# A change to a kernel

A Trainium2 kernel in raw Bass. Each change is traced through the code before it is run; then its result is given, and at the end why.

## The inputs

From the reference program:

~~~python
kernel_name = 'mk_flamingo_gated_d2_seqx_r4_04c359'
~~~

The reference program's inputs, by name, type and shape:

~~~text
x: float32 [16, 100, 256]
ctx_1024: float32 [16, 361, 256]
mask_Bx1x1xS2_ff0: float32 [16, 1, 1, 361]
g_xattn: float32 [2]
g_ffn: float32 [2]
L0_xattn_Wq: float32 [256, 1024]
L0_xattn_bq: float32 [1024]
L0_xattn_Wk: float32 [256, 1024]
L0_xattn_bk: float32 [1024]
L0_xattn_Wv: float32 [256, 1024]
L0_xattn_bv: float32 [1024]
L0_xattn_Wo: float32 [1024, 256]
L0_xattn_bo: float32 [256]
L0_xattn_ln_gamma: float32 [256]
L0_xattn_ln_beta: float32 [256]
L0_ffn_router_w: float32 [8, 256]
L0_ffn_router_b: float32 [8]
L0_ffn_lang_w: float32 [4, 256]
L0_ffn_lang_b: float32 [4]
L0_ffn_w1: float32 [8, 256, 1024]
L0_ffn_b1: float32 [8, 1024]
L0_ffn_w2: float32 [8, 1024, 256]
L0_ffn_b2: float32 [8, 256]
L1_xattn_Wq: float32 [256, 256]
L1_xattn_bq: float32 [256]
L1_xattn_Wk: float32 [256, 256]
L1_xattn_bk: float32 [256]
L1_xattn_Wv: float32 [256, 256]
L1_xattn_bv: float32 [256]
L1_xattn_Wo: float32 [256, 256]
L1_xattn_bo: float32 [256]
L1_ffn_gate_w: float32 [8, 256]
L1_ffn_up_w: float32 [8, 256, 256]
L1_ffn_up_b: float32 [8, 256]
L1_ffn_down_w: float32 [8, 256, 256]
L1_ffn_down_b: float32 [8, 256]
L1_ffn_sh_up_w: float32 [256, 256]
L1_ffn_sh_up_b: float32 [256]
L1_ffn_sh_down_w: float32 [256, 256]
L1_ffn_sh_down_b: float32 [256]
~~~

## The kernel

This version passes the check below. Parts that the changes do not touch are left out, as marked.

~~~python
from contextlib import ExitStack
import concourse.bass as bass
from concourse import mybir
F32 = mybir.dt.float32
F32R = mybir.dt.float32r
U32 = mybir.dt.uint32
ALU = mybir.AluOpType
ACT = mybir.ActivationFunctionType
AX = mybir.AxisListType
P = 128
B, S, D = 16, 100, 256
NTOK = B * S
SC = 361
H = 16
DC = D // P
# ... lines 16 to 22 left out
E = 8
HID0, HID1 = 1024, 256
HC0, HC1 = HID0 // P, HID1 // P
TC = 400
NTC = NTOK // TC
BPC = TC // S
LN_EPS = 1e-5
# ... lines 30 to 40 left out
def wait(eng, sem, value):
    if isinstance(value, int) and value <= 0:
        return
    eng.wait_ge(sem, value)
# ... lines 45 to 48 left out
    for sem, value in waits:
# ... lines 50 to 56 left out
def allocate_persistent(nc, ctx, t):
    def sb(name, shape, dt=F32):
        return ctx.enter_context(nc.sbuf_tensor(name, shape, dt))
    t.x = sb("x_rows", [S, B, D])
    t.xT = [sb(f"xnormT_{k}", [P, DC, NTOK], F32R) for k in ("hi", "lo")]
    t.ident = sb("identity", [P, P])
# ... lines 63 to 66 left out
    t.tanh_g = sb("tanh_g", [S, 4])
    t.minus_half = sb("minus_half", [S, B])
    t.mv0 = sb("mean_var0", [S, B, 2])
    t.rstd0 = sb("rstd0", [S, B])
    t.xn = sb("xnorm_rows", [S, D])
def prepare(nc, t, dram, inputs):
    with ExitStack() as ctx:
        def sem(name):
            return ctx.enter_context(nc.semaphore(name))
# ... lines 76 to 79 left out
        turned, high_ready, low_ready = sem("pre_turned"), sem("pre_high"), sem("pre_low")
        stats_ready, ident_ready = sem("pre_stats_ready"), sem("pre_ident_ready")
        weights_low, q_low = sem("pre_weights_low"), sem("pre_q_low")
        stats = ctx.enter_context(nc.sbuf_tensor("pre_stats", [S, B, 6], F32))
        var_eps = ctx.enter_context(nc.sbuf_tensor("pre_var_eps", [S, B], F32))
        xn = [ctx.enter_context(nc.sbuf_tensor(f"pre_xn{k}", [S, D], F32)) for k in range(4)]
        ps = [ctx.enter_context(nc.psum_tensor(f"pre_ps{k}", [P, DC, S], F32)) for k in range(4)]
# ... lines 87 to 90 left out
        def _(sp):
# ... lines 92 to 100 left out
            sp.wait_ge(inputs.rows_in, 64)
        @block.gpsimd
        def _(pool):
            pool.memset(t.ident[:], 0.0).then_inc(pool_own, 1)
            pool.memset(t.minus_half[:], -0.5).then_inc(pool_own, 1)
# ... lines 106 to 120 left out
        def _(act):
            act.wait_ge(g_in, 32)
            act.activation(t.tanh_g[:], t.gate_rows[:], ACT.Tanh).then_inc(act_own, 1)
# ... lines 124 to 131 left out
            for b in range(B):
# ... lines 133 to 136 left out
                act.wait_ge(turned, b + 1)
                act.copy(t.xT[0][:, :, b * S:(b + 1) * S], ps[b % 4][:]).then_inc(high_ready, 1)
        @block.vector
        def _(dve):
            for k in range(2):
                dve.wait_ge(x_in[k], 16)
                for b in range(k * HALF, (k + 1) * HALF):
                    dve.bn_stats(stats[:, b, :], t.x[:, b, :]).then_inc(dve_own, 1)
# ... lines 145 to 148 left out
            for b in range(B + 2):
# ... lines 150 to 152 left out
                if b < B:
                    if b >= 4:
                        dve.wait_ge(turned, b - 3)
                    dve.tensor_scalar(xn[b % 4][:], t.x[:, b, :], t.mv0[:, b, 0:1], t.rstd0[:, b:b + 1],
                                      ALU.subtract, ALU.mult).then_inc(xn_ready, 1)
                if b >= 2:
                    c = b - 2
                    dve.wait_ge(high_ready, c + 1)
                    cols = slice(c * S, (c + 1) * S)
                    dve.tensor_tensor(t.xT[1][:, :, cols], ps[c % 4][:], t.xT[0][:, :, cols].bitcast(F32),
                                      ALU.subtract).then_inc(low_ready, 1)
            inputs.split_low(dve, "q", q_low)
        @block.tensor
        def _(pe):
            pe.wait_ge(ident_ready, 1)
            for b in range(B):
# ... lines 169 to 173 left out
                ins.then_inc(turned, 1)
LAG_T, LAG_V = 2, 3
RING = 3
PAIRS = B // 2
class Job:
    def __init__(self, part, kind, batch, args, step):
        self.part, self.kind, self.batch, self.args, self.step = part, kind, batch, args, step
# ... lines 181 to 217 left out
    if odd and h in (1, 3):
# ... lines 219 to 222 left out
class Plan:
    def __init__(self, side_jobs, prologue, act_kinds, dve_kinds):
        self.kinds = {"act": act_kinds, "dve": dve_kinds}
        self.jobs, count = [], {"all": 0, "act": 0, "dve": 0}
        for part in PARTS:
            if part == "last":
                for key in count:
                    count[key] += (PAIRS - 3) * self.per[key]
            before = dict(count)
            for where, (kind, batch, args) in self._listed(part, side_jobs, prologue):
                job = Job(part, kind, batch, args, where)
                job.n, job.n_act, job.n_dve = count["all"], count["act"], count["dve"]
                count["all"] += 1
                count["act"] += kind in act_kinds
                count["dve"] += kind in dve_kinds
                self.jobs.append(job)
            if part == "middle":
                self.per = {key: count[key] - before[key] for key in count}
                assert self.per["all"] % RING == 0
# ... lines 242 to 258 left out
    def before(self, job, far=RING):
# ... lines 260 to 268 left out
class AttentionInputs:
    def __init__(self, nc, ctx, t, dram, layer):
        L0 = layer == 0
        n = f"a{layer}_"
        nch = CH0 if L0 else DC
        width = nch * P
        def sb(name, shape, dt=F32):
            return ctx.enter_context(nc.sbuf_tensor(n + name, shape, dt))
        def parts(name, shape):
            return [sb(f"{name}_{k}", shape, F32R) for k in ("hi", "lo")]
        def sem(name):
            return ctx.enter_context(nc.semaphore(n + name))
        self.nc, self.t, self.dram, self.n = nc, t, dram, n
        self.L0, self.nch, self.width, self.pre = L0, nch, width, f"L{layer}_xattn_"
        self.wq, self.wk, self.wv = (parts(w, [P, DC, width]) for w in ("wq", "wk", "wv"))
        self.wo = parts("wo", [P, nch, D])
        self.ctx_raw = sb("ctx_raw", [P, DC, SC])
        self.cT = [parts(f"ctxT{k}", [P, DC, CW]) for k in range(2)]
        self.bv_rows, self.bo_rows = sb("bv_rows", [S, width]), sb("bo_rows", [S, D])
        if L0:
            self.gamma, self.beta = sb("gamma_rows", [S, D]), sb("beta_rows", [S, D])
        self.w_in = {k: sem(f"w{k}_loaded") for k in "kqvo"}
        self.w_high, self.rows_in = sem("weights_high"), sem("rows_loaded")
        self.ctx_in, self.ctx_high, self.ctx_low = sem("ctx_loaded"), sem("ctx_high"), sem("ctx_low")
        self.scale = {"k": 1.0, "q": DK0 ** -0.5 if L0 else -(DK1 ** -0.5), "v": 1.0, "o": 1.0}
        self.parts = {"k": self.wk, "q": self.wq, "v": self.wv, "o": self.wo}
# ... lines 295 to 297 left out
    def load(self, sp):
# ... lines 299 to 305 left out
        sp.dma_start(self.bo_rows[:], self.dram[self.pre + "bo"].to_broadcast([S, D])).then_inc(self.rows_in, 16)
# ... lines 307 to 311 left out
    def split_context_high(self, act):
        act.wait_ge(self.ctx_in, 16)
        act.copy(self.cT[0][0][:, :, 0:SC], self.ctx_raw[:]).then_inc(self.ctx_high, 1)
    def split_context_low(self, pool):
        pool.wait_ge(self.ctx_high, 1)
        pool.tensor_tensor(self.cT[0][1][:, :, 0:SC], self.ctx_raw[:], self.cT[0][0][:, :, 0:SC].bitcast(F32),
                           ALU.subtract).then_inc(self.ctx_low, 1)
# ... lines 319 to 331 left out
def attention(nc, t, dram, layer, inputs):
# ... lines 333 to 349 left out
    with ExitStack() as ctx:
        def sb(name, shape, dt=F32):
            return ctx.enter_context(nc.sbuf_tensor(n + name, shape, dt))
        def ps(name):
            return ctx.enter_context(nc.psum_tensor(n + name, [P, 512], F32))
        def parts(name, shape):
            return [sb(f"{name}_{k}", shape, F32R) for k in ("hi", "lo")]
        def sem(name):
            return ctx.enter_context(nc.semaphore(n + name))
# ... lines 359 to 370 left out
        stats = sb("bn_stats", [S, 2, 6])
        mv = sb("mean_var", [S, 2, 2])
        var_eps = sb("var_eps", [S, 2])
        rstd = sb("rstd", [S, 2])
# ... lines 375 to 396 left out
        turned, av = sem("probs_turned"), sem("values_done")
# ... lines 398 to 423 left out
        def steps(name):
            if name == "prologue":
                return []
            return [(local, h) for local in range(1 if name == "tail" else 2) for h in range(H)]
# ... lines 428 to 441 left out
        def _(sp):
            def load_context(b):
                wait(sp, ctx_high, b)
                wait(sp, ctx_low, b)
# ... lines 446 to 448 left out
            def load_mask(b, k):
                wait(sp, mask_ready, b - 1)
# ... lines 451 to 462 left out
        def _(pe):
            def job(name, pair, j):
                b = 2 * pair + j.batch
                bank, old = r_ps[j.n % RING], plan.before(j)
# ... lines 467 to 483 left out
                elif j.kind == "Q":
                    c, half = j.args
                    m = 2 * S if half is None else S
                    cols = xcols(b + (half or 0), m)
# ... lines 488 to 509 left out
            def scores_of(name, pair, local, h):
# ... lines 511 to 519 left out
                wait(pe, exped if L0 else neg_max, g - 1)
# ... lines 521 to 528 left out
            def turn(name, pair, local, h):
# ... lines 530 to 536 left out
                ins.then_inc(turned, 1)
            def values(name, pair, local, h):
                pe.wait_ge(*copied_at(pair, local, h))
                if h % hpo == 0:
                    wait(pe, o_scaled, o_per * (2 * pair + local) + h // hpo)
# ... lines 542 to 565 left out
        def _(pool):
# ... lines 567 to 582 left out
            if L0:
                pool.tensor_scalar(gamma[:], gamma[:], t.tanh_g[:, 0:1], None, ALU.mult).then_inc(scaled, 1)
                pool.tensor_scalar(beta[:], beta[:], t.tanh_g[:, 0:1], None, ALU.mult).then_inc(scaled, 1)
                pool.wait_ge(scaled, 2)
            base = 0 if L0 else 3
            def split_low(b, k):
                pool.wait_ge(ctx_high, b + 1)
                pool.tensor_tensor(cT[k][1][:, :, 0:SC], ctx_raw[:], cT[k][0][:, :, 0:SC].bitcast(F32),
                                   ALU.subtract).then_inc(ctx_low, 1)
            def inverse_root(k, stats_sem, out_sem, b, links):
                wait_apart(pool, (stats_sem, b + 1))
                pool.tensor_scalar(var_eps[:, k:k + 1], mv[:, k, 1:2], LN_EPS, None, ALU.add).then_inc(pool_chain, 1)
                pool.wait_ge(pool_chain, links + 1)
                pool.tensor_tensor(rstd[:, k:k + 1], var_eps[:, k:k + 1], t.minus_half[:, 0:1],
                                   ALU.pow).then_inc(out_sem, 1)
            def add_bv(pair, local, half):
                cols = slice(half * 512, half * 512 + 512) if L0 else slice(0, width)
                pool.wait_ge(o_scaled, o_per * (2 * pair + local) + half + 1)
                pool.tensor_tensor(o_rows[:, cols], o_rows[:, cols], bv_rows[:, cols], ALU.add).then_inc(o_biased, 1)
            def mask_queries(pair, local):
                for c in range(nch):
                    pool.wait_ge(q_parts, nch * pair + c + 1)
                    wait(pool, scores, G(pair, local, 0) - H)
# ... lines 606 to 612 left out
            def enlarge_mask(b, k, loads):
                wait_apart(pool, (mask_in[k], 16 * loads), (neg_max, H * (b - 1)))
                pool.tensor_scalar(mask_big[k][:], mask_rows[k][:], 1e9, None, ALU.mult).then_inc(mask_ready, 1)
            def part(name, pair):
# ... lines 617 to 623 left out
                for local, h in steps(name):
# ... lines 625 to 628 left out
                    if L0 and h == 6 and p is not None:
                        pool.wait_ge(base_norm, p + 1)
                        pool.tensor_tensor(xn_bo[:], xn_bo[:], bo_rows[:], ALU.add).then_inc(base_ready, 1)
# ... lines 632 to 635 left out
                    if L0 and h == 11 and p is not None:
                        pool.wait_ge(z_ready, p + 1)
                        pool.tensor_tensor(z[:], z[:], gamma[:], ALU.mult).then_inc(pool_chain, 1)
                        pool.wait_ge(pool_chain, base + 4 * p + 2)
                        pool.tensor_tensor(z[:], z[:], beta[:], ALU.add).then_inc(pool_chain, 1)
                        pool.wait_ge(pool_chain, base + 4 * p + 3)
                        pool.tensor_tensor(brow(p), brow(p), z[:], ALU.add).then_inc(x_ready, 1)
# ... lines 643 to 655 left out
        def _(act):
            biases = {"K": t.bias[:, slice(*span(f"bk{layer}"))], "Q": t.bq0s if L0 else t.bq1s}
            def split_high(b, k):
# ... lines 659 to 661 left out
                act.copy(cT[k][0][:, :, 0:SC], ctx_raw[:]).then_inc(ctx_high, 1)
            def probabilities(name, pair, local, h):
                g = G(pair, local, h)
                act.wait_ge(neg_max, g + 1)
                wait(act, turned, g - 3)
# ... lines 667 to 673 left out
            def copy_turned(pair, local, h):
                g = G(pair, local, h)
                act.wait_ge(turned, g + 1)
                wait(act, av, g - 3)
                act.copy(pT[h % 4][:], t_ps[h % 2][0:KR, 0:KT * S].rearrange("k (t s) -> k t s", s=S))\
                   .then_inc(copied[1], 1)
            def read(name, pair, j):
# ... lines 681 to 683 left out
                bank = r_ps[j.n % RING]
# ... lines 685 to 689 left out
                elif j.kind == "Q":
# ... lines 691 to 693 left out
                    if not L0:
                        wait(act, q_parts, nch * (pair + int(j.batch == 2) - 1) + c + 1)
# ... lines 696 to 726 left out
        def _(dve):
# ... lines 728 to 732 left out
            def maximum(name, pair, local, h):
                g = G(pair, local, h)
                if L0:
                    dve.wait_ge(scores, g + 1)
                    wait(dve, exped, g - 3)
# ... lines 738 to 745 left out
            def copy_turned(pair, local, h):
                g = G(pair, local, h)
                dve.wait_ge(turned, g + 1)
                wait(dve, av, g - 3)
                dve.tensor_copy(pT[h % 4][:], t_ps[h % 2][0:KR, 0:KT * S].rearrange("k (t s) -> k t s", s=S))\
                   .then_inc(copied[0], 1)
            def scale_o(pair, local, half):
                m, b = hpo, 2 * pair + local
                dve.wait_ge(av, H * b + hpo * (half + 1))
                wait(dve, o_scaled, o_per * b + half)
# ... lines 756 to 760 left out
                dve.tensor_tensor(to, o[:, :, 0:dv], row_inv[:, 0:m, None].to_broadcast([S, m, dv]),
                                  ALU.mult).then_inc(o_scaled, 1)
            def read(name, pair, j):
                b = 2 * pair + j.batch
                bank = r_ps[j.n % RING]
                if j.kind == "Q" and not L0:
# ... lines 767 to 769 left out
                    wait(dve, q_masked, 2 * nch * (pair + int(j.batch == 2)))
                    dve.tensor_copy(q_part[0][:, c, :], q_flat[:, c, :]).then_inc(q_high, 1)
                    dve.wait_ge(q_high, k + 1)
                    dve.tensor_tensor(q_part[1][:, c, :], q_flat[:, c, :], q_part[0][:, c, :].bitcast(F32),
                                      ALU.subtract).then_inc(q_parts, 1)
# ... lines 775 to 800 left out
                elif j.kind == "OP":
# ... lines 802 to 806 left out
                    if not L0:
                        dve.scalar_tensor_tensor(out=brow(b), in0=y[:], scalar=t.tanh_g[:, 1:2], in1=brow(b),
                                                 op0=ALU.mult, op1=ALU.add).then_inc(x_ready, 1)
# ... lines 810 to 815 left out
            def mean_var(k, rows, b, at, out):
                link(dve.bn_stats(stats[:, k, :], rows), b, at)
                dve.bn_aggr(mv[:, k, :], stats[:, k, :]).then_inc(out, 1)
            def part(name, pair):
# ... lines 820 to 823 left out
                for local, h in steps(name):
# ... lines 825 to 832 left out
                    if p is not None:
# ... lines 834 to 848 left out
                        if h == 13:
                            dve.wait_ge(x_rstd, p + 1)
                            dve.tensor_scalar(t.xn[:], brow(p), mv[:, 1, 0:1], rstd[:, 1:2],
                                              ALU.subtract, ALU.mult).then_inc(xn_ready, 1)
# ... lines 853 to 855 left out
class Router:
    LAST = 8
    def __init__(self, nc, ctx, t, dram, layer, banks):
        def sb(name, shape, dt=F32):
            return ctx.enter_context(nc.sbuf_tensor(n + name, shape, dt))
        def sem(name):
            return ctx.enter_context(nc.semaphore(n + name))
        n = f"r{layer}_"
        self.t, self.dram, self.layer, self.banks = t, dram, layer, banks
        self.nr = nr = NR if layer == 0 else E
        self.w_raw = sb("w_raw", [P, DC, nr])
        self.w = [sb(f"w_{k}", [P, DC, nr], F32R) for k in ("hi", "lo")]
        self.bias = sb("bias_rows", [S, nr])
        self.logitT = sb("logitT", [nr, NTOK])
        self.logit = sb("logit", [S, B, nr])
        self.prob = sb("prob", [S, B, E])
        self.lang = sb("lang", [S, B, 4])
        self.mix = sb("mix", [S, B, 4])
        self.one = sb("one_per_token", [S, B])
        self.inv = sb("inverse", [S, B])
        self.top = sb("top8", [S, B, E])
        self.index = sb("index", [S, B, E], U32)
        self.index_f = sb("index_f", [S, B, 2])
        self.iota = sb("iota", [S, E])
        self.hit = [sb(f"hit{k}", [S, B, E]) for k in range(2)]
        self.gates = sb("gates", [S, B, E])
        self.w_in, self.w_split, self.chain = sem("w_loaded"), sem("w_split"), sem("dve_chain")
        self.logits_done, self.logits_read, self.logit_turned = (
            sem("logits_done"), sem("logits_read"), sem("logit_turned"))
        self.ask_exp, self.exp_done = sem("ask_exp"), sem("exp_done")
        self.gates_ready, self.gates_turned, self.gatesT_ready, self.gates_out = (
            sem("gates_ready"), sem("gates_turned"), sem("gatesT_ready"), sem("gates_stored"))
        self.links = 0
# ... lines 889 to 894 left out
    def store_gates(self, sp):
        sp.wait_ge(self.gatesT_ready, NTC)
# ... lines 897 to 907 left out
    def turn_logits(self, pe):
        pe.wait_ge(self.logits_read, NTC)
# ... lines 910 to 949 left out
    def softmax_start(self, dve, to, x, m):
        self.link(dve, dve.tensor_reduce(self.one[:], x, AX.X, ALU.max))
        dve.tensor_tensor(to, x, self.per_token(self.one, m), ALU.subtract).then_inc(self.ask_exp, 1)
# ... lines 953 to 960 left out
    def stage(self, dve, k):
        L0, logit, mix, lang, prob, top = self.layer == 0, self.logit, self.mix, self.lang, self.prob, self.top
        turned = self.banks[0][0:S, 0:B * self.nr].rearrange("s (b e) -> s b e", e=self.nr)
# ... lines 964 to 971 left out
        if L0 and k == 1:
            self.softmax_end(dve, lang[:], 4, 0)
            self.link(dve, dve.tensor_tensor(mix[:, :, 0:3], lang[:, :, 0:3], lang[:, :, 1:4], ALU.add))
            self.link(dve, dve.tensor_copy(mix[:, :, 3:4], lang[:, :, 3:4]))
        if k == 2:
            if L0:
                for e in range(0, E, 4):
                    ins = dve.scalar_tensor_tensor(out=logit[:, :, e:e + 4], in0=mix[:], scalar=0.1,
                                                   in1=logit[:, :, e:e + 4], op0=ALU.mult, op1=ALU.add)
                self.link(dve, ins)
            self.softmax_start(dve, prob[:], logit[:, :, 0:E], E)
        if k == 3:
            self.softmax_end(dve, prob[:], E, 1 if L0 else 0)
# ... lines 985 to 992 left out
        if k == 6:
            dve.tensor_copy(self.index_f[:], self.index[:, :, 0:2])
            self.link(dve, dve.tensor_tensor(self.one[:], top[:, :, 0], top[:, :, 1], ALU.add))
            if not L0:
                self.link(dve, dve.tensor_scalar(self.one[:], self.one[:], 1e-20, None, ALU.add))
            self.link(dve, dve.reciprocal(self.inv[:], self.one[:]))
        if k == 7:
            dve.tensor_tensor(top[:, :, 0:2], top[:, :, 0:2], self.per_token(self.inv, 2), ALU.mult)
            for i in range(2):
                ins = dve.tensor_tensor(self.hit[i][:], self.iota[:, None, :].to_broadcast([S, B, E]),
                                        self.per_token(self.index_f[:, :, i], E), ALU.is_equal)
            self.link(dve, ins)
        if k == 8:
            for i in range(2):
                ins = dve.tensor_tensor(self.hit[i][:], self.hit[i][:], self.per_token(top[:, :, i], E), ALU.mult)
# ... lines 1008 to 1014 stand in the diff
        def sb(name, shape, dt=F32):
            return ctx.enter_context(nc.sbuf_tensor(n + name, shape, dt))
        def ps(name):
            return ctx.enter_context(nc.psum_tensor(n + name, [P, 512], F32))
        def sem(name):
            return ctx.enter_context(nc.semaphore(n + name))
        w1 = [[sb(f"w1_{k}{p}", [P, DC, HID0], F32R) for p in ("hi", "lo")] for k in range(2)]
        w2 = [[sb(f"w2_{k}{p}", [P, HC0, D], F32R) for p in ("hi", "lo")] for k in range(2)]
        raw = [sb(f"w_raw{k}", [P, 1024]) for k in range(4)]
        b2 = sb("b2_rows", [E, D])
        gate = [sb(f"gate{k}", [P, NTOK]) for k in range(2)]
        h = [sb(f"hidden{k}", [P, TC]) for k in range(4)]
        h_parts = [[sb(f"hidden{k}{p}", [P, TC], F32R) for p in ("hi", "lo")] for k in range(4)]
        gated = [sb(f"gated{k}", [P, TC]) for k in range(DC)]
        h_ps = [ps(f"ps_hidden{k}") for k in range(2)]
        spare = [ps(f"ps_spare{k}") for k in range(2)]
        y_ps = [[ps(f"ps_y{k}{d}") for d in range(DC)] for k in range(2)]
        raw_in = [sem(f"raw_in{k}") for k in range(4)]
        w_high, w_low, b2_in = sem("w_high"), sem("w_low"), sem("b2_loaded")
        gate_in = [sem(f"gate_loaded{k}") for k in range(2)]
        init_done, init_read = sem("init_done"), sem("init_read")
        hidden, activated, high, split = sem("hidden_done"), sem("activated"), sem("hidden_high"), sem("hidden_split")
# ... lines 1037 to 1046 stand in the diff
                part("middle", i)
            part("last", E // 2 - 1)
            part("tail", E // 2)
        def steps(name):
            return [(e, c, k) for e in range(2) for c in range(NTC) for k in range(HC0)]
        def step_no(pair, e, c, k):
            return 2 * STEPS * pair + STEPS * e + HC0 * c + k
        @block.sync
        def _(sp):
            def load(e, k):
                wait(sp, w_low, 4 * e + k - 3)
                e_ = slice(e, e + 1) if isinstance(e, int) else bass.ds(e, 1)
# ... lines 1059 to 1061 left out
                else:
                    rows = slice((k - 2) * 4 * P, (k - 1) * 4 * P)
                    sp.dma_start(raw[k][:].rearrange("p (c d) -> p c d", d=D),
                                 dram["L0_ffn_w2"][e_, rows, :].rearrange("a (c p) d -> p (a c) d", p=P))\
                        .then_inc(raw_in[k], 16)
            def load_gate(e, slot):
                wait(sp, y_read, NTC * (e - 1))
# ... lines 1069 to 1079 left out
            with sp.Fori(1, E // 2) as i:
# ... lines 1081 to 1086 left out
        def raw_piece(k):
            return raw[k][:] if k < 2 else raw[k][:].rearrange("p (c d) -> p c d", d=D)
        @block.gpsimd
        def _(pool):
            def low(e, slot, k):
                pool.wait_ge(w_high, 4 * e + k + 1)
                to = w_piece(slot, k)
                pool.tensor_tensor(to[1], raw_piece(k), to[0].bitcast(F32), ALU.subtract).then_inc(w_low, 1)
            def add_up(name, pair, e, c):
                m = NTC * (2 * pair + e) + c
                if name == "first" and m < NTC:
                    pool.wait_ge(init_read, DC * (m + 1))
                for d in range(DC):
                    pool.wait_ge(y_read, m + 1)
                    acc = t.accT[:, d, c * TC:(c + 1) * TC]
                    ins = pool.tensor_tensor(acc, acc, gated[d][:], ALU.add)
                ins.then_inc(summed, 1)
            for k in range(4):
                low(0, 0, k)
            def part(name, pair):
                for e, c in ((e, c) for e in range(2) for c in range(NTC)):
                    if name == "tail":
                        if (e, c) == (0, 0):
                            add_up(name, pair, -1, NTC - 1)
                        continue
                    if not (name == "first" and e == 0 and c == 0):
# ... lines 1113 to 1118 stand in the diff
            def high_of(e, slot, k):
                act.wait_ge(raw_in[k], 16 * (e + 1))
                wait(act, y_done, STEPS * (e - 1))
                act.copy(w_piece(slot, k)[0], raw_piece(k)).then_inc(w_high, 1)
# ... lines 1123 to 1129 stand in the diff
                    b = t.bias[:, at:at + 1] if isinstance(at, int) else t.bias[:, bass.ds(at, 1)]
                    act.activation(h[k % 4][:], h_ps[k % 2][:, 0:TC], ACT.Gelu, bias=b).then_inc(activated, 1)
                    if k == 5 and not (name == "last" and e == 1):
                        high_of(2 * pair + e + 1, 1 - e, c)
                    if name == "first" and s in EXP_AT:
                        router.exponents(act, EXP_AT[s])
                    if name == "first" and s - 1 in INIT_AT:
                        c = INIT_AT[s - 1]
                        act.wait_ge(init_done, c + 1)
                        for d in range(DC):
                            ins = act.copy(t.accT[:, d, c * TC:(c + 1) * TC], spare[d][:, 0:TC])
                            ins.then_inc(init_read, 1)
            walk(act, part)
        @block.vector
# ... lines 1144 to 1149 stand in the diff
                dve.wait_ge(gate_in[e % 2], 16 * (pair + 1 + e // 2))
                wait(dve, summed, m)
                for d in range(DC):
                    ins = dve.tensor_tensor(gated[d][:], y_ps[c % 2][d][:, 0:TC],
                                            gate[e % 2][:, c * TC:(c + 1) * TC], ALU.mult)
                ins.then_inc(y_read, 1)
            def part(name, pair):
                for e, c, k in steps(name):
# ... lines 1158 to 1163 stand in the diff
                        router.copy_gates(dve, COPY_AT[s])
                    dve.wait_ge(activated, s + 1)
                    wait(dve, y_done, s - 3)
                    dve.tensor_copy(h_parts[k % 4][0][:], h[k % 4][:]).then_inc(high, 1)
                    dve.wait_ge(high, s + 1)
                    dve.tensor_tensor(h_parts[k % 4][1][:], h[k % 4][:], h_parts[k % 4][0][:].bitcast(F32),
                                      ALU.subtract).then_inc(split, 1)
                    if k == 2 and not (name == "first" and e == 0 and c <= 1):
                        read_y(pair, e if c else e - 1, (c - 1) % NTC)
                    if name == "first" and (e, c, k) == (0, 2, 0):
# ... lines 1174 to 1179 stand in the diff
            router.logits(pe)
            router.turn_logits(pe)
            def start_sums(c):
                if c == 0:
                    pe.wait_ge(b2_in, 16)
                    pe.wait_ge(router.gatesT_ready, NTC)
                wait(pe, init_read, DC * c)
                for d in range(DC):
                    ins = pe.matmul(spare[d][:, 0:TC], b2[:, d * P:(d + 1) * P],
                                    t.gatesT[:, c * TC:(c + 1) * TC], start=True, stop=True)
                ins.then_inc(init_done, 1)
            def hidden_of(pair, e, c, k):
# ... lines 1192 to 1194 left out
                wait(pe, activated, s - 1)
                for d in range(DC):
                    ins = three_pass(pe, h_ps[k % 2][:, 0:TC], [x[:, d, k * P:(k + 1) * P] for x in w1[e]],
                                     [x[:, d, c * TC:(c + 1) * TC] for x in t.xT], d == 0, d == DC - 1)
                ins.then_inc(hidden, 1)
            def output_of(pair, e, c, k):
                s = step_no(pair, e, c, k)
                m = NTC * (2 * pair + e) + c
                pe.wait_ge(split, s + 1)
                if k == 0:
                    wait(pe, y_read, m - 1)
                for d in range(DC):
                    ins = three_pass(pe, y_ps[c % 2][d][:, 0:TC], [x[:, k, d * P:(d + 1) * P] for x in w2[e % 2]],
                                     [x[:] for x in h_parts[k % 4]], k == 0, k == HC0 - 1)
                ins.then_inc(y_done, 1)
            def part(name, pair):
                for e, c, k in steps(name):
# ... lines 1212 to 1217 stand in the diff
                    output_of(pair, back // STEPS, back % STEPS // HC0, back % HC0)
                    if name == "first" and s in TURN_AT:
                        router.turn_gates(pe, TURN_AT[s])
# ... lines 1221 to 1241 stand in the diff
        @block.sync
        def _(sp):
            inputs.load(sp)
# ... lines 1245 to 1303 stand in the diff
        @block.scalar
        def _(act):
# ... lines 1306 to 1314 stand in the diff
    W = DC * HID1 + HC1 * D
    n = "e1_"
    with ExitStack() as ctx:
        def sb(name, shape, dt=F32):
            return ctx.enter_context(nc.sbuf_tensor(n + name, shape, dt))
        def ps(name):
            return ctx.enter_context(nc.psum_tensor(n + name, [P, 512], F32))
        def sem(name):
            return ctx.enter_context(nc.semaphore(n + name))
        w = [sb(f"w_{p}", [P, NE, W], F32R) for p in ("hi", "lo")]
        raw = [sb(f"w_raw{k}", [P, W]) for k in range(2)]
        b2 = sb("b2_rows", [E, D])
        gate = [sb(f"gate{k}", [P, E, TC]) for k in range(2)]
# ... lines 1328 to 1332 left out
        y_ps = [[ps(f"ps_y{k}{d}") for d in range(DC)] for k in range(2)]
# ... lines 1334 to 1337 left out
        hidden, activated, gated, high, split = (
            sem("hidden_done"), sem("activated"), sem("gated"), sem("hidden_high"), sem("hidden_split"))
        y_done, y_read, turned, x_done, stored = (
            sem("y_done"), sem("y_read"), sem("turned"), sem("x_done"), sem("stored"))
        router = Router(nc, ctx, t, dram, 1, h_ps)
        with nc.Block() as block:
            @block.sync
            def _(sp):
                def load(e):
# ... lines 1347 to 1349 left out
                    a = dram["L1_ffn_up_w"][e] if e < E else dram["L1_ffn_sh_up_w"]
# ... lines 1351 to 1361 left out
            def _(pool):
                for e in range(NE):
                    pool.wait_ge(w_high, e + 1)
                    pool.tensor_tensor(w[1][:, e, :], raw[e % 2][:], w[0][:, e, :].bitcast(F32),
                                       ALU.subtract).then_inc(w_low, 1)
            @block.scalar
            def _(act):
                def high_of(e):
                    act.wait_ge(raw_in[e % 2], 32 * (e // 2 + 1))
                    act.copy(w[0][:, e, :], raw[e % 2][:]).then_inc(w_high, 1)
# ... lines 1372 to 1397 left out
        steps = [(e, k) for e in range(NE) for k in range(HC1)]
        @block.sync
        def _(sp):
            def load_gates(c):
                wait(sp, gated, E * HC1 * (c - 1))
# ... lines 1403 to 1406 left out
            for b in range(B):
                sp.wait_ge(x_done, b + 1)
# ... lines 1409 to 1411 left out
        def _(act):
            def read_y(c):
                act.wait_ge(y_done, STEPS * (c + 1))
                wait(act, turned, BPC * c)
# ... lines 1416 to 1420 left out
            def part(name, c):
                for e, k in steps if name != "tail" else ():
                    s = STEPS * c + HC1 * e + k
                    act.wait_ge(hidden, s + 1)
                    wait(act, split, s - 2)
# ... lines 1426 to 1434 left out
        def _(dve):
            def finish(b):
                dve.wait_ge(turned, b + 1)
                dve.scalar_tensor_tensor(out=t.x[:, b, :], in0=o_ps[0:S, 0:D], scalar=t.tanh_g[:, 3:4],
                                         in1=t.x[:, b, :], op0=ALU.mult, op1=ALU.add).then_inc(x_done, 1)
            def part(name, c):
                for e, k in steps if name != "tail" else ():
                    s = STEPS * c + HC1 * e + k
                    dve.wait_ge(activated, s + 1)
                    wait(dve, y_done, s - 2)
                    src = h[s % 3]
                    if e < E:
# ... lines 1447 to 1449 left out
                        dve.tensor_tensor(src[:], h[s % 3][:], gate[c % 2][:, e, :], ALU.mult).then_inc(gated, 1)
                        dve.wait_ge(gated, E * HC1 * c + HC1 * e + k + 1)
                    dve.tensor_copy(h_parts[s % 3][0][:], src[:]).then_inc(high, 1)
                    dve.wait_ge(high, s + 1)
                    dve.tensor_tensor(h_parts[s % 3][1][:], src[:], h_parts[s % 3][0][:].bitcast(F32),
                                      ALU.subtract).then_inc(split, 1)
# ... lines 1456 to 1462 left out
        def _(pe):
            pe.wait_ge(b2_in, 16)
            def hidden_of(c, e, k):
                s = STEPS * c + HC1 * e + k
                wait(pe, activated, s - 2)
# ... lines 1468 to 1471 left out
            def output_of(c, e, k):
                s = STEPS * c + HC1 * e + k
                if e == 0 and k == 0:
                    wait(pe, y_read, c - 1)
                    for d in range(DC):
                        pe.matmul(y_ps[c % 2][d][:, 0:TC], b2[:, d * P:(d + 1) * P],
                                  t.gatesT[:, c * TC:(c + 1) * TC], start=True, stop=False)
                pe.wait_ge(split, s + 1)
                for d in range(DC):
                    ins = three_pass(pe, y_ps[c % 2][d][:, 0:TC], [x[:, e, k, d * P:(d + 1) * P] for x in down],
                                     [x[:] for x in h_parts[s % 3]], False, (e, k) == (NE - 1, HC1 - 1))
                ins.then_inc(y_done, 1)
            def turn(b):
                c, j = b // BPC, b % BPC
                pe.wait_ge(y_read, c + 1)
                wait(pe, x_done, b)
                for d in range(DC):
                    ins = pe.transpose(o_ps[0:S, d * P:(d + 1) * P], yT[:, d, j * S:(j + 1) * S], t.ident[:])
                ins.then_inc(turned, 1)
            def part(name, c):
                for e, k in steps:
                    at = HC1 * e + k
                    if name != "tail":
                        hidden_of(c, e, k)
                    back = at - LAG_Y
                    if not (name == "first" and back < 0 or name == "tail" and back >= 0):
                        output_of(c + back // STEPS, back % STEPS // HC1, back % HC1)
                    if name not in ("first", "tail") and at in OUT_STEPS:
                        turn(BPC * (c - 1) + OUT_STEPS.index(at))
                if name == "tail":
                    for j in range(BPC):
                        turn(BPC * (c - 1) + j)
            walk(pe, part)
def flamingo_layers(nc, dram, out):
    t = Core()
    with ExitStack() as persistent:
        allocate_persistent(nc, persistent, t)
        with ExitStack() as ctx:
            inputs = AttentionInputs(nc, ctx, t, dram, 0)
            prepare(nc, t, dram, inputs)
# ... lines 1512 to 1522 stand in the diff
            experts1(nc, t, dram, out)
_PLAIN = ["x", "g_xattn", "g_ffn"] + [f"L{l}_xattn_W{k}" for l in range(2) for k in "qkvo"] + [
    "L0_ffn_w1", "L0_ffn_w2", "L0_ffn_b2", "L1_ffn_up_w", "L1_ffn_down_w", "L1_ffn_down_b",
    "L1_ffn_sh_up_w", "L1_ffn_sh_down_w"]
_ROWS = ["L0_xattn_bv", "L0_xattn_bo", "L0_xattn_ln_gamma", "L0_xattn_ln_beta", "L1_xattn_bv", "L1_xattn_bo"]
def kernel(**inputs):
    import numpy as _np
    import concourse.bacc as _bacc
    from concourse import mybir as _mybir
    from concourse.bass_utils import run_bass_kernel_spmd as _run
    a = {k: _np.asarray(v) for k, v in inputs.items()}
# ... lines 1534 to 1545 left out
    arrays, dram = {}, {}
    for name, v in sent.items():
        v = _np.ascontiguousarray(v)
        arrays[f"in_{name}_dram"] = v
        dram[name] = nc.dram_tensor(f"in_{name}_dram", v.shape, _mybir.dt.from_np(v.dtype), kind="ExternalInput").ap()
    dram["gates"] = nc.dram_tensor("gates_scratch", (E, NTOK), _mybir.dt.float32, kind="Internal").ap()
    out = nc.dram_tensor("out_0_dram", (B, S, D), _mybir.dt.float32, kind="ExternalOutput").ap()
# ... lines 1553 to 1555 left out
~~~

## The check

Each version is built for the chip and then run in the instruction-level simulator with its race detector on. The run must end, and the outputs must be finite and agree with the reference within bounds. A version can fail by a data race, a semaphore race, a deadlock, NaN or inf, wrong values, a read of memory that it has not written, or a refusal by the build. The simulator fills memory that was never written with NaN and refuses most reads of bytes that still belong to an earlier tile.

## Change 1, to the kernel above

~~~diff
--- before.py
+++ after.py
@@ -1008,7 +1008,7 @@
             self.link(dve, ins)
             dve.tensor_tensor(self.gates[:], self.hit[0][:], self.hit[1][:], ALU.add).then_inc(self.gates_ready, 1)
 LAG_Y = 2
-def experts0(nc, t, dram):
+def experts0(nc, t, dram, closing):
     STEPS = NTC * HC0
     n = "e0_"
     with ExitStack() as ctx:
@@ -1037,10 +1037,18 @@
         y_done, y_read, summed = sem("y_done"), sem("y_read"), sem("summed")
         router = Router(nc, ctx, t, dram, 0, spare)
         block = ctx.enter_context(nc.Block())
+        closing.use(spare[0:1], spare[1:2])
         STAGE_AT = {0: 0, 2: 1, 3: 2, 5: 3, 6: 4, 7: 5, 8: 6, 9: 7, 10: 8}
         EXP_AT = {1: 0, 4: 1}
         TURN_AT, COPY_AT = {11: (0, 1), 12: (2, 3)}, {12: (0, 1), 13: (2, 3)}
         INIT_AT = {14 + c: c for c in range(NTC)}
+        def closed_at(name, s, k):
+            if name == "last" and s >= STEPS or name == "tail":
+                s += 2 * STEPS if name == "tail" else 0
+                b, odd = divmod(s - STEPS - 12 - k, 2)
+                if odd == 0 and 0 <= b < N_CLOSED:
+                    return b
+            return None
         def walk(eng, part):
             part("first", 0)
             with eng.Fori(1, E // 2 - 1) as i:
@@ -1113,6 +1121,14 @@
                         add_up(name, pair, e if c else e - 1, (c - 1) % NTC)
                     if not (name == "last" and e == 1):
                         low(2 * pair + e + 1, 1 - e, c)
+                        continue
+                    for k in range(HC0):
+                        if (b := closed_at(name, STEPS + HC0 * c + k, 1)) is not None:
+                            closing.root(pool, b)
+                if name == "tail":
+                    for s in range(HC0):
+                        if (b := closed_at(name, s, 1)) is not None:
+                            closing.root(pool, b)
             walk(pool, part)
         @block.scalar
         def _(act):
@@ -1123,7 +1139,11 @@
             for k in range(4):
                 high_of(0, 0, k)
             def part(name, pair):
-                for e, c, k in steps(name) if name != "tail" else ():
+                for e, c, k in steps(name):
+                    if (b := closed_at(name, STEPS * e + HC0 * c + k, 4)) is not None:
+                        closing.high(act, b)
+                    if name == "tail":
+                        continue
                     s = step_no(pair, e, c, k)
                     wait_apart(act, (hidden, s + 1), (split, s - 3))
                     at = (2 * pair + e) * HC0 + k
@@ -1144,6 +1164,13 @@
         def _(dve):
             router.split_weights(dve)
             router.copy_logits(dve)
+            def close(name, s):
+                if (b := closed_at(name, s, 4)) is not None:
+                    closing.low(dve, b)
+                if (b := closed_at(name, s, 2)) is not None:
+                    closing.norm(dve, b)
+                if (b := closed_at(name, s, 1)) is not None:
+                    closing.add_to_x(dve, b)
             def read_y(pair, e, c):
                 m = NTC * (2 * pair + e) + c
                 dve.wait_ge(y_done, HC0 * (m + 1))
@@ -1158,6 +1185,7 @@
                     if name == "tail":
                         if (e, c, k) == (0, 0, 0):
                             read_y(pair, -1, NTC - 1)
+                        close(name, STEPS * e + HC0 * c + k)
                         continue
                     s = step_no(pair, e, c, k)
                     if name == "first" and s in COPY_AT:
@@ -1174,6 +1202,7 @@
                         read_y(pair, 0, 0)
                     if name == "first" and s in STAGE_AT:
                         router.stage(dve, STAGE_AT[s])
+                    close(name, STEPS * e + HC0 * c + k)
             walk(dve, part)
         @block.tensor
         def _(pe):
@@ -1212,6 +1241,11 @@
                     s = STEPS * e + HC0 * c + k
                     if name != "tail":
                         hidden_of(pair, e, c, k)
+                    if (b := closed_at(name, s, 0)) is not None:
+                        pe.wait_ge(summed, NTC * (E - 1) + b // BPC + 1)
+                        closing.turn_y(pe, b)
+                    if (b := closed_at(name, s, 3)) is not None:
+                        closing.turn_x(pe, b)
                     back = STEPS * e + HC0 * c + k - LAG_Y
                     if name == "first" and back < 0 or name == "tail" and back >= 0:
                         continue
@@ -1221,21 +1255,80 @@
                     if name == "first" and s in INIT_AT:
                         start_sums(INIT_AT[s])
             walk(pe, part)
-def close_layer0(nc, t, inputs):
+class Closing:
+    def __init__(self, nc, ctx, t):
+        n = "c_"
+        def sb(name, shape):
+            return ctx.enter_context(nc.sbuf_tensor(n + name, shape, F32))
+        def sem(name):
+            return ctx.enter_context(nc.semaphore(n + name))
+        self.t = t
+        self.stats = [sb(f"stats{k}", [S, 6]) for k in range(2)]
+        self.mv = [sb(f"mean_var{k}", [S, 2]) for k in range(4)]
+        self.var_eps, self.rstd = sb("var_eps", [S, 4]), sb("rstd", [S, 4])
+        self.xn = [sb(f"xnorm{k}", [S, D]) for k in range(2)]
+        self.y_turned, self.x_done, self.stats_done = sem("y_turned"), sem("x_done"), sem("stats_done")
+        self.mv_done, self.eps_done, self.root_done = sem("mv_done"), sem("eps_done"), sem("root_done")
+        self.xn_done, self.x_turned, self.high_done, self.low_done = (
+            sem("xn_done"), sem("x_turned"), sem("high_done"), sem("low_done"))
+    def use(self, y_banks, x_banks):
+        self.y_banks, self.x_banks = y_banks, x_banks
+    def turn_y(self, pe, i):
+        m = len(self.y_banks)
+        wait(pe, self.x_done, i - m + 1)
+        for d in range(DC):
+            ins = pe.transpose(self.y_banks[i % m][0:S, d * P:(d + 1) * P],
+                               self.t.accT[:, d, i * S:(i + 1) * S], self.t.ident[:])
+        ins.then_inc(self.y_turned, 1)
+    def add_to_x(self, dve, i):
+        t = self.t
+        dve.wait_ge(self.y_turned, i + 1)
+        dve.scalar_tensor_tensor(out=t.x[:, i, :], in0=self.y_banks[i % len(self.y_banks)][0:S, 0:D],
+                                 scalar=t.tanh_g[:, 2:3], in1=t.x[:, i, :],
+                                 op0=ALU.mult, op1=ALU.add).then_inc(self.x_done, 1)
+        dve.wait_ge(self.x_done, i + 1)
+        dve.bn_stats(self.stats[i % 2][:], t.x[:, i, :]).then_inc(self.stats_done, 1)
+        dve.wait_ge(self.stats_done, i + 1)
+        wait(dve, self.xn_done, i - 3)
+        dve.bn_aggr(self.mv[i % 4][:], self.stats[i % 2][:]).then_inc(self.mv_done, 1)
+    def root(self, pool, i):
+        k = i % 4
+        pool.wait_ge(self.mv_done, i + 1)
+        pool.tensor_scalar(self.var_eps[:, k:k + 1], self.mv[k][:, 1:2], LN_EPS, None, ALU.add)\
+            .then_inc(self.eps_done, 1)
+        pool.wait_ge(self.eps_done, i + 1)
+        pool.tensor_tensor(self.rstd[:, k:k + 1], self.var_eps[:, k:k + 1], self.t.minus_half[:, 0:1],
+                           ALU.pow).then_inc(self.root_done, 1)
+    def norm(self, dve, i):
+        dve.wait_ge(self.root_done, i + 1)
+        wait(dve, self.x_turned, i - 1)
+        dve.tensor_scalar(self.xn[i % 2][:], self.t.x[:, i, :], self.mv[i % 4][:, 0:1],
+                          self.rstd[:, i % 4:i % 4 + 1], ALU.subtract, ALU.mult).then_inc(self.xn_done, 1)
+    def turn_x(self, pe, i):
+        m = len(self.x_banks)
+        pe.wait_ge(self.xn_done, i + 1)
+        wait(pe, self.low_done, i - m + 1)
+        for d in range(DC):
+            ins = pe.transpose(self.x_banks[i % m][:, d * S:(d + 1) * S], self.xn[i % 2][:, d * P:(d + 1) * P],
+                               self.t.ident[0:S, 0:S])
+        ins.then_inc(self.x_turned, 1)
+    def turned(self, i):
+        bank = self.x_banks[i % len(self.x_banks)]
+        return bank[:, 0:DC * S].rearrange("p (c s) -> p c s", s=S)
+    def high(self, act, i):
+        act.wait_ge(self.x_turned, i + 1)
+        act.copy(self.t.xT[0][:, :, i * S:(i + 1) * S], self.turned(i)).then_inc(self.high_done, 1)
+    def low(self, dve, i):
+        cols = slice(i * S, (i + 1) * S)
+        dve.wait_ge(self.high_done, i + 1)
+        dve.tensor_tensor(self.t.xT[1][:, :, cols], self.turned(i), self.t.xT[0][:, :, cols].bitcast(F32),
+                          ALU.subtract).then_inc(self.low_done, 1)
+N_CLOSED = 10
+def close_layer0(nc, t, closing, inputs):
     with ExitStack() as ctx:
-        def sem(name):
-            return ctx.enter_context(nc.semaphore("c_" + name))
-        stats = [ctx.enter_context(nc.sbuf_tensor(f"c_stats{k}", [S, 6], F32)) for k in range(2)]
-        mv = [ctx.enter_context(nc.sbuf_tensor(f"c_mv{k}", [S, 2], F32)) for k in range(4)]
-        var_eps = ctx.enter_context(nc.sbuf_tensor("c_var_eps", [S, 4], F32))
-        rstd = ctx.enter_context(nc.sbuf_tensor("c_rstd", [S, 4], F32))
-        xn = [ctx.enter_context(nc.sbuf_tensor(f"c_xn{k}", [S, D], F32)) for k in range(2)]
-        y_ps = [ctx.enter_context(nc.psum_tensor(f"c_ps_y{k}", [S, D], F32)) for k in range(3)]
-        x_ps = [ctx.enter_context(nc.psum_tensor(f"c_ps_x{k}", [P, DC, S], F32)) for k in range(3)]
-        y_turned, x_done, stats_done = sem("y_turned"), sem("x_done"), sem("stats_done")
-        mv_done, eps_done, root_done, xn_done = sem("mv_done"), sem("eps_done"), sem("root_done"), sem("xn_done")
-        x_turned, high_done, low_done = sem("x_turned"), sem("high_done"), sem("low_done")
-        weights_low, q_low = sem("weights_low"), sem("q_low")
+        banks = [ctx.enter_context(nc.psum_tensor(f"c_ps{k}", [P, 512], F32)) for k in range(6)]
+        closing.use(banks[0:3], banks[3:6])
+        weights_low, q_low = (ctx.enter_context(nc.semaphore(k)) for k in ("c_weights_low", "c_q_low"))
         inputs.stage(ctx)
         block = ctx.enter_context(nc.Block())
         L2, L3 = 2, 3
@@ -1245,59 +1338,25 @@
             sp.wait_ge(inputs.rows_in, 32)
         @block.tensor
         def _(pe):
-            for b in range(B + L2):
+            for b in range(N_CLOSED, B + L2):
                 if b < B:
-                    if b >= 3:
-                        pe.wait_ge(x_done, b - 2)
-                    for d in range(DC):
-                        ins = pe.transpose(y_ps[b % 3][:, d * P:(d + 1) * P], t.accT[:, d, b * S:(b + 1) * S],
-                                           t.ident[:])
-                    ins.then_inc(y_turned, 1)
-                if b >= L2:
-                    c = b - L2
-                    pe.wait_ge(xn_done, c + 1)
-                    if c >= 3:
-                        pe.wait_ge(low_done, c - 2)
-                    for d in range(DC):
-                        ins = pe.transpose(x_ps[c % 3][:, d, :], xn[c % 2][:, d * P:(d + 1) * P],
-                                           t.ident[0:S, 0:S])
-                    ins.then_inc(x_turned, 1)
+                    closing.turn_y(pe, b)
+                if b - L2 >= N_CLOSED:
+                    closing.turn_x(pe, b - L2)
         @block.vector
         def _(dve):
-            for b in range(B + L3):
+            for b in range(N_CLOSED, B + L3):
                 if b < B:
-                    dve.wait_ge(y_turned, b + 1)
-                    dve.scalar_tensor_tensor(out=t.x[:, b, :], in0=y_ps[b % 3][:], scalar=t.tanh_g[:, 2:3],
-                                             in1=t.x[:, b, :], op0=ALU.mult, op1=ALU.add).then_inc(x_done, 1)
-                    dve.wait_ge(x_done, b + 1)
-                    dve.bn_stats(stats[b % 2][:], t.x[:, b, :]).then_inc(stats_done, 1)
-                    dve.wait_ge(stats_done, b + 1)
-                    if b >= 4:
-                        dve.wait_ge(xn_done, b - 3)
-                    dve.bn_aggr(mv[b % 4][:], stats[b % 2][:]).then_inc(mv_done, 1)
-                if 1 <= b <= B:
-                    c = b - 1
-                    dve.wait_ge(root_done, c + 1)
-                    if c >= 2:
-                        dve.wait_ge(x_turned, c - 1)
-                    dve.tensor_scalar(xn[c % 2][:], t.x[:, c, :], mv[c % 4][:, 0:1], rstd[:, c % 4:c % 4 + 1],
-                                      ALU.subtract, ALU.mult).then_inc(xn_done, 1)
-                if b >= L3:
-                    c = b - L3
-                    cols = slice(c * S, (c + 1) * S)
-                    dve.wait_ge(high_done, c + 1)
-                    dve.tensor_tensor(t.xT[1][:, :, cols], x_ps[c % 3][:], t.xT[0][:, :, cols].bitcast(F32),
-                                      ALU.subtract).then_inc(low_done, 1)
+                    closing.add_to_x(dve, b)
+                if N_CLOSED <= b - 1 < B:
+                    closing.norm(dve, b - 1)
+                if b - L3 >= N_CLOSED:
+                    closing.low(dve, b - L3)
             inputs.split_low(dve, "q", q_low)
         @block.gpsimd
         def _(pool):
-            for b in range(B):
-                k = b % 4
-                pool.wait_ge(mv_done, b + 1)
-                pool.tensor_scalar(var_eps[:, k:k + 1], mv[k][:, 1:2], LN_EPS, None, ALU.add).then_inc(eps_done, 1)
-                pool.wait_ge(eps_done, b + 1)
-                pool.tensor_tensor(rstd[:, k:k + 1], var_eps[:, k:k + 1], t.minus_half[:, 0:1],
-                                   ALU.pow).then_inc(root_done, 1)
+            for b in range(N_CLOSED, B):
+                closing.root(pool, b)
             inputs.split_context_low(pool)
             for k in "kvo":
                 inputs.split_low(pool, k, weights_low)
@@ -1306,9 +1365,8 @@
             inputs.split_context_high(act)
             for k in "kqvo":
                 inputs.split_high(act, k)
-            for b in range(B):
-                act.wait_ge(x_turned, b + 1)
-                act.copy(t.xT[0][:, :, b * S:(b + 1) * S], x_ps[b % 3][:]).then_inc(high_done, 1)
+            for b in range(N_CLOSED, B):
+                closing.high(act, b)
 def experts1(nc, t, dram, out):
     NE = E + 1
     STEPS = NE * HC1
@@ -1512,11 +1570,12 @@
             attention(nc, t, dram, 0, inputs)
         with ExitStack() as ctx:
             t.accT = ctx.enter_context(nc.sbuf_tensor("accT", [P, DC, NTOK], F32))
+            closing = Closing(nc, ctx, t)
             with ExitStack() as gates:
                 t.gatesT = gates.enter_context(nc.sbuf_tensor("gatesT0", [E, NTOK], F32))
-                experts0(nc, t, dram)
+                experts0(nc, t, dram, closing)
             inputs = AttentionInputs(nc, ctx, t, dram, 1)
-            close_layer0(nc, t, inputs)
+            close_layer0(nc, t, closing, inputs)
             attention(nc, t, dram, 1, inputs)
         with ExitStack() as ctx:
             t.gatesT = ctx.enter_context(nc.sbuf_tensor("gatesT1", [E, NTOK], F32))
~~~

### Trace

1. Diff, in order.
 - `experts0` takes `closing`. `closing.use(spare[0:1], spare[1:2])` gives it one y bank and one x bank.
 - `closed_at(name, s, k)` maps steps of "last" (s >= STEPS) and "tail" to a batch.
 - Pool: `closing.root` after the `add_up` of "last", e = 1, plus a tail loop.
 - Scalar: `closing.high` at offset 4; the step loop now also runs in the tail.
 - Vector: `close` (low at 4, norm at 2, add_to_x at 1) at the end of each step, tail included.
 - Tensor: `turn_y` at offset 0, `turn_x` at offset 3, both ahead of `output_of`.
 - `Closing`: stats (2), mv (4), var_eps, rstd, xn (2), ten semaphores. `N_CLOSED = 10`.
 - `close_layer0` handles batches 10..15 with six fresh banks.
 - The caller builds `Closing` beside `accT`.

2. Constants. NTOK = 1600, TC = 400, NTC = 4, HC0 = 8, so STEPS = 32; BPC = 4; E = 8; LAG_Y = 2. In "last", offset k hits batch b at s = 44 + k + 2b. In the tail, s has 64 added. Hence turn_y(b) is at 44+2b, add_to_x and root at 45+2b, norm at 46+2b, turn_x at 47+2b, high and low at 48+2b. "last" ends at 63. For b = 9 that gives turn_y 62, add_to_x 63, norm 64 (tail 0), turn_x 65 (tail 1), high/low 66 (tail 2). For b = 8, high/low fall on tail 0.

3. Does turn_y read finished sums? `pe.wait_ge(summed, NTC * (E - 1) + b // BPC + 1)` gives 29 for b = 0..3. `summed` reaches 29 after `add_up` with m = 28, expert 7 chunk 0. Pool issues that at (e,c) = (1,1), after the vector's `read_y(pair, 1, 0)` at s = 42. That needs `y_done` 8*29, whose last output (step 39) is issued at tensor step 41. Tensor waits at 44, so the chain is satisfiable. For b = 4 (s = 52) the read is at 50; for b = 8 (s = 60) it is at 58. No batch above 9 is turned here, and b = 9 needs only chunk 2.

4. Can pool's order block the vector in the middle? Roots 2..5 follow `add_up` of chunk 1, which needs `read_y` at vector step 50. norm(2) is also at step 50, but `close` stands after `read_y` in that step, so `y_read` is already up. Root 6 follows `add_up` of chunk 2, needing `read_y` at 58; norm(6) is at 58, again after it. Both close by this order.

5. Bank reuse. turn_y(i) with m = 1 waits `x_done` >= i, so the vector has read the bank. turn_x(i) waits `low_done` >= i; low(i-1) follows `high_done`, so both readers are finished. xn has two buffers: norm(i) waits `x_turned` >= i-1, which is the turn of i-2. mv has four: add_to_x waits `xn_done` >= i-3. The `stats` pair is consumed in place, after `stats_done`.

6. Is xT overwritten while the experts read it? high(0) is at s = 48, while the last hidden matmul on chunk 0 is at s = 39. high waits `x_turned`, and the Trainium skill states that matmuls start and complete in program order, so that increment covers the earlier reads. For b = 8 the write is at 64 and chunk 2 was last read at 55. Ordered.

7. Middle trip b = 5. Tensor 54 turns y; vector 55 waits `y_turned` 6, then adds; pool waits `mv_done` 6; vector 56 norms; tensor 57 waits `xn_done` 6. Vector 56 needs the hidden result of step 56, issued at tensor 56, and `y_done` three steps back, both earlier on the tensor queue. No cycle here.

8. Last trip, b = 9, across the boundary. Could the reordered tail wait on itself? Tensor at tail s = 0: no hidden; offset 0 gives 20, b = 10, rejected; offset 3 gives 17, odd. back = -2, so step 62's output is issued. At tail s = 1: offset 3 gives 1 + 64 - 32 - 12 - 3 = 18, b = 9. So `closing.turn_x(pe, 9)` issues `pe.wait_ge(self.xn_done, i + 1)`, that is 10, before `back = ... - LAG_Y` = -1 and the `output_of` for step 63.

9. Who raises `xn_done` to 10? Only norm(9). On the vector, "last" s = 63 gives 63 - 46 = 17, odd, and s = 62 gives b = 8. norm(9) therefore lies at tail s = 0. There the printed order is `read_y(pair, -1, NTC - 1)` and then `close(name, ...)`.

10. What does that `read_y` need? pair = E // 2 = 4, so m = 4*(8 - 1) + 3 = 31, and `dve.wait_ge(y_done, HC0 * (m + 1))` asks for 256. Each `output_of` adds one; there are 8 experts * 32 = 256 outputs. The 256th is step 63, which tensor issues at tail s = 1, after turn_x(9).

11. The ring is closed: tensor waits for `xn_done` 10 before the 256th output; the vector waits for `y_done` 256 before norm(9). `y_done` stands at 255 and `xn_done` at 9. Both are waits on in-order instruction streams, so neither can pass. No other engine increments either semaphore in the printed lines. In the version before, tensor had no wait on norm in the tail, so the two outputs simply drained.

12. Remaining places. Scalar's tail high(8) waits `x_turned` 9, from tensor step 63, which is met; high(9) would wait on the stuck turn. Pool's tail `add_up` waits `y_read` 32, also stuck. The pool tail loop yields no batch, since s = 1 gives b = 10. `close_layer0` starts at 10 with semaphores at 10 from the earlier use, and its counts match: turn_y(10) with m = 3 waits `x_done` 8. Removed waits on `x_done`, `low_done`, `xn_done` and `x_turned` reappear in the methods.

13. Legality and space. The pool operands of `root` are SBUF only; the transposes write PSUM and are read by vector and scalar. `Closing` adds about 2.2 KB per partition (xn 2048 bytes, the rest under 150), small growth; attention's total cannot be formed from the printed lines.

14. Weighing. No race or illegal operand appears in the printed lines before the tail. The cycle between turn_x(9) and the final `read_y` follows from fixed program order and holds on every schedule. The forecast is that the run stops in the tail of `experts0`, with tensor, vector, pool and scalar all waiting.

Verdict before the run: it deadlocks (chance of passing: 3 in 100).

### Result

The version deadlocked.

~~~text
DeadlockException: Deadlock detected!
simulate(): machine quiescent with 8 timeline(s) still parked — deadlock:
  Core 0: DVE waits for PE, PE waits for DVE.
  The program has branches, so an instruction said to be still to come may never run.
  Core 0: DVE is stuck at I-8333 (EventSemaphore, just before kernel.py:1180): e0_y_done (Sem175) is 255 and must be >= 256. PE I-11372 (Matmult, kernel.py:54) would add 1, but comes 8 instructions after I-11363, where PE is stuck.
  Core 0: PE is stuck at I-11363 (EventSemaphore, just before kernel.py:1312): c_xn_done (Sem156) is 9 and must be >= 10. DVE I-8340 (TensorScalarPtr, kernel.py:1305) would add 1, but comes 5 instructions after I-8333, where DVE is stuck; 6 more instructions would add to it.
  Core 0: SP is stuck at I-11385 (EventSemaphore, just before kernel.py:299): barrier_Pool_Activation_PE_DVE_SP_release (Sem97) is 0 and must be >= 1. PL I-11388 (EventSemaphore, just before kernel.py:1297) would add 4, but comes 5 instructions after I-5599, where PL is stuck; 4 more instructions would add to it.
  Core 0: PL is stuck at I-5599 (TensorTensor, kernel.py:1110): e0_y_read (Sem176) is 31 and must be >= 32. DVE I-8335 (TensorTensor, kernel.py:1180) would add 1, but comes 2 instructions after I-8333, where DVE is stuck.
  Core 0: ACT is stuck at I-6850 (TensorCopy, kernel.py:1320): c_x_turned (Sem157) is 9 and must be >= 10. PE I-11365 (Matmult, kernel.py:1312) would add 1, but comes 2 instructions 
~~~

## Trying a fix

Steps 10 and 11 found this: DVE's e0_y_done at 255 of 256 and PE's c_xn_done at 9 of 10 are that cycle. PE also needs low(8) there, so the vector's whole tail `close` at step 0 must precede `read_y`; tensor order can stay.

~~~diff
--- before.py
+++ after.py
@@ -1184,7 +1184,7 @@
                 for e, c, k in steps(name):
                     if name == "tail":
+                        close(name, STEPS * e + HC0 * c + k)
                         if (e, c, k) == (0, 0, 0):
                             read_y(pair, -1, NTC - 1)
-                        close(name, STEPS * e + HC0 * c + k)
                         continue
                     s = step_no(pair, e, c, k)
~~~

At tail step 0, low(8) needs high(8) and the turn of step 63; norm(9) needs root(9), which Pool issues before its tail `add_up`. All are available, so `turn_x(pe, 9)` passes and the last output raises `e0_y_done` to 256. Banks, counts and space are unchanged. The remaining risk is a fault in `close_layer0`, whose counts continue from 10, or a race in code that never ran; the printed waits appear to cover both. Chance of passing: 90 in 100.

The patched version passed the check.

The pass confirms that low(8) and norm(9) can run before the tail `read_y`, and that the batches left to `close_layer0` agree with the reference; the patched version was not run on a chip. The patch cures the fault. It gives up only the old place of the last `read_y`, now behind those two calls on DVE. Issuing `turn_x(9)` after the final `output_of` is another place to mend, not run.

## Why change 1 failed

The deciding rule comes from the code: each engine's program is in order, so a wait holds everything after it. `turn_x(9)` has a second wait, for `low_done` 9, and `low(8)` stood behind the same `read_y`. Before change 1 the tail `read_y` was safe because PE's tail only drained outputs. A chip would hang too; the Trainium skill's hang page lists unsatisfiable semaphore waits as a cause.

The trace in hindsight. The trace's forecast was right. Steps 8 to 11 decided it, and their counts match the message.

Step 7 is false in "`y_done` three steps back": the wait for s - 3 counts outputs up to step s - 4, so step 56 needs the output of step 52, issued at tensor 54. Its conclusion stands.

Steps 8 to 11 leave out the wait of `turn_x(9)` for `low_done`.

The result confirms step 12 for ACT and Pool. The pass of the patched version shows no further failure in the simulator. Step 13 left attention's space open; that version builds.

To carry over. When work is interleaved into a software pipeline, its drain part included, list each engine's waits in issue order. Check that no increment another engine waits for stands behind a wait for an output which that other engine issues only after its own wait.
